# A change to a kernel

A Trainium2 kernel in raw Bass. Each change is traced through the code before it is run; then its result is given, and at the end why.

## The inputs

From the reference program:

~~~python
kernel_name = 'mk_prb_d1_jaxref_r4_488456'
_drawn_inputs = setup_inputs
def setup_inputs(seed: int=0):
    np.random.seed(seed)
    _w = jnp.asarray
    def _L0_attn_setup():
        import jax, jax.numpy as jnp
        import numpy as np
        B, L, D = (4, 1024, 256)
        LN_EPS = 1e-05
        SCAN_EPS = 1e-08
        key = jax.random.key(seed)
        ks = jax.random.split(key, 5)
        s = 1.0 / np.sqrt(D)
        return {'X': jax.random.normal(ks[0], (B, L, D), dtype=jnp.float32), 'Wa': jax.random.normal(ks[1], (D, D), dtype=jnp.float32) * s, 'ba': jnp.zeros((D,), dtype=jnp.float32), 'Wb': jax.random.normal(ks[2], (D, D), dtype=jnp.float32) * s, 'bb': jnp.zeros((D,), dtype=jnp.float32), 'Wc': jax.random.normal(ks[3], (D, D), dtype=jnp.float32) * s, 'bc': jnp.zeros((D,), dtype=jnp.float32), 'gamma': jnp.ones((D,), dtype=jnp.float32), 'beta': jnp.zeros((D,), dtype=jnp.float32), 'h0': jax.random.normal(ks[4], (1, D), dtype=jnp.float32)}
    _L0_attn_in = _L0_attn_setup()
    def _L0_ffn_setup():
        import jax, jax.numpy as jnp
        import numpy as np
        EMB = 256
        FF = 4 * EMB
        def _ternary(w):
            scale = jnp.maximum(jnp.mean(jnp.abs(w)), 1e-08)
            w_t = jnp.clip(jnp.round(w / scale), -1.0, 1.0)
            return w + jax.lax.stop_gradient(w_t - w)
        key = jax.random.key(seed)
        kx, k1, k2, kb1, kb2 = jax.random.split(key, 5)
        x = jax.random.normal(kx, (4, 512, EMB), dtype=jnp.float32)
        lim1 = 1.0 / np.sqrt(EMB)
        lim2 = 1.0 / np.sqrt(FF)
        W1 = jax.random.uniform(k1, (FF, EMB), jnp.float32, -lim1, lim1)
        b1 = jax.random.uniform(kb1, (FF,), jnp.float32, -lim1, lim1)
        W2 = jax.random.uniform(k2, (EMB, FF), jnp.float32, -lim2, lim2)
        b2 = jax.random.uniform(kb2, (EMB,), jnp.float32, -lim2, lim2)
        return {'x': x, 'W1': W1, 'b1': b1, 'W2': W2, 'b2': b2}
    _L0_ffn_in = _L0_ffn_setup()
    _d = {'L0_attn_X': _L0_attn_in['X'], 'L0_attn_Wa': _L0_attn_in['Wa'], 'L0_attn_ba': _L0_attn_in['ba'], 'L0_attn_Wb': _L0_attn_in['Wb'], 'L0_attn_bb': _L0_attn_in['bb'], 'L0_attn_Wc': _L0_attn_in['Wc'], 'L0_attn_bc': _L0_attn_in['bc'], 'L0_attn_gamma': _L0_attn_in['gamma'], 'L0_attn_beta': _L0_attn_in['beta'], 'L0_attn_h0': _L0_attn_in['h0'], 'L0_ffn_W1': _L0_ffn_in['W1'], 'L0_ffn_b1': _L0_ffn_in['b1'], 'L0_ffn_W2': _L0_ffn_in['W2'], 'L0_ffn_b2': _L0_ffn_in['b2']}
    _x0 = _d['L0_attn_X']
    _d['L0_attn_X'] = jax.random.normal(jax.random.fold_in(jax.random.key(seed), 1), (4, 1024, 256), dtype=_x0.dtype)
    del _x0
    return _d
def setup_inputs(seed=0):
    import zlib
    import numpy as np
    out = dict(_drawn_inputs(seed))
    spreads = {'L0_attn_ba': (0.0, 0.8),
     'L0_attn_bb': (0.0, 2.0),
     'L0_attn_bc': (0.0, 2.0),
     'L0_attn_gamma': (1.0, 0.6),
     'L0_attn_beta': (0.0, 0.8)}
    factors = {'L0_attn_Wa': 8.0,
     'L0_attn_Wb': 8.0,
     'L0_attn_Wc': 8.0,
     'L0_attn_h0': 39.373,
     'L0_ffn_b1': 24.272,
     'L0_ffn_b2': 64.0}
    for name, (base, spread) in spreads.items():
        noise = np.random.default_rng([zlib.crc32(name.encode()), seed]).standard_normal(out[name].shape)
        drawn = base * np.exp(spread * noise) if base else spread * noise
        out[name] = jnp.asarray(drawn.astype(out[name].dtype))
    for name, factor in factors.items():
        out[name] = (out[name] * factor).astype(out[name].dtype)
    return out
~~~

## The kernel

This version passes the check below. Parts that the changes do not touch are left out, as marked.

~~~python
from contextlib import ExitStack
import concourse.bass as bass
from concourse import mybir
P = 128
ALU = mybir.AluOpType
ACT = mybir.ActivationFunctionType
AXIS = mybir.AxisListType
F32 = mybir.dt.float32
F16 = mybir.dt.float16
LN_EPS = 1e-5
SCAN_EPS = 1e-8
TERNARY_EPS = 1e-8
ROW_SCALE = 2.0**10
WEIGHT_SCALE = 2.0**6
PROJ_SCALE = ROW_SCALE * WEIGHT_SCALE
LOG_FLOOR = 2.0**-63
ROUNDER = 1.5 * 2.0**23
G_BUFFERS = 5
PIECES = 4
def build(nc, X, Wa, ba, Wb, bb, Wc, bc, gamma, beta, h0, W1, b1, W2, b2, out):
    TILES, L, D = X.shape
    FF = W1.shape[0]
    SUBS = L // P
    KB = D // P
    FB = FF // P
    HALF = L // 2
    HSUBS = SUBS // 2
    NPROJ = 3 * KB
# ... lines 29 to 35 stand in the diff
    with ExitStack() as ctx:
        def sb(name, shape, dt=F32):
            return ctx.enter_context(nc.sbuf_tensor(name, shape, dt))
        def sem(name):
            return ctx.enter_context(nc.semaphore(name))
        slot = [ctx.enter_context(nc.psum_tensor(f"slot{i}", [P, L], F32)) for i in range(4)]
        rows = sb("rows", [P, TILES * SUBS * D])
        xn = sb("xn", [P, SUBS, D])
        zn = sb("zn", [P, SUBS, D])
# ... lines 45 to 48 left out
        x_hi = sb("x_hi", [P, SUBS, KB, P], F16)
        x_lo = sb("x_lo", [P, SUBS, KB, P], F16)
        z_hi = [sb(f"z_hi{i}", [P, SUBS, KB, P], F16) for i in range(2)]
        z_lo = [sb(f"z_lo{i}", [P, SUBS, KB, P], F16) for i in range(2)]
        gate = [sb(f"gate{i}", [P, KB, L]) for i in range(2)]
        keep = sb("keep", [P, KB, L])
        state = sb("state", [P, KB, L])
# ... lines 56 to 73 left out
        par = sb("par", [P, NPAR])
        par_scaled = sb("par_scaled", [P, NPROJ + KB])
# ... lines 76 to 82 stand in the diff
        table_probe = sb("table_probe", [P, 1])
        w_hi = sb("w_hi", [P, KB, NPROJ * P], F16)
        w_lo = sb("w_lo", [P, KB, NPROJ * P], F16)
        w1T = sb("w1T", [P, FB, KB, P], F16)
        w2T = sb("w2T", [P, FB, D], F16)
        def flat(t, a, b):
            return t[:, a:b, :].rearrange("p a b -> p (a b)")
        w_proj = flat(gelu, 0, 2)[:, 0:NPROJ * D].rearrange("p (j d) -> p j d", d=D)
        w1_rows = flat(g_hi, 0, 4).bitcast(F32)
        w1_tern = flat(g_lo, 0, 2)
# ... lines 93 to 99 stand in the diff
        par_loaded = sem("par_loaded")
        proj_loaded = [sem(f"proj_loaded{i}") for i in range(3)]
        w1_loaded = sem("w1_loaded")
        w2_loaded = [sem(f"w2_loaded{k}") for k in range(KB)]
        out_stored = sem("out_stored")
        pool_consts = sem("pool_consts")
# ... lines 106 to 108 left out
        gamma_ready = sem("gamma_ready")
        par_turned = sem("par_turned")
        par_ready = sem("par_ready")
        proj_turned = sem("proj_turned")
# ... lines 113 to 119 stand in the diff
        mean_abs = sem("mean_abs")
        mean_floored = sem("mean_floored")
# ... lines 122 to 128 stand in the diff
        bn_done = sem("bn_done")
        halves_done = sem("halves_done")
# ... lines 131 to 133 left out
        zero_placed = sem("zero_placed")
        xn_done = sem("xn_done")
        zn_done = sem("zn_done")
        residual_done = sem("residual_done")
        z_turned = sem("z_turned")
        z_hi_first = sem("z_hi_first")
        z_lo_first = sem("z_lo_first")
        x_turned = sem("x_turned")
        x_hi_first = sem("x_hi_first")
        x_lo_first = sem("x_lo_first")
# ... lines 144 to 146 left out
        x_lo_made = sem("x_lo_made")
        z_hi_turned = sem("z_hi_turned")
# ... lines 149 to 154 stand in the diff
        log_done = sem("log_done")
# ... lines 156 to 161 stand in the diff
        mixed_done = sem("mixed_done")
        up_summed = sem("up_summed")
# ... lines 164 to 169 left out
        def tile_rows(t, first, n):
            at = (t * SUBS + first) * D
            return rows[:, at:at + n * D]
        def last_block(t, s):
# ... lines 174 to 183 stand in the diff
        def _(sp):
            n = SUBS // PIECES
            for i in range(PIECES):
# ... lines 187 to 198 stand in the diff
                sp.dma_start(tile_rows(t, 0, SUBS).rearrange("p (s d) -> p s d", d=D),
                             x_rows[:, t]).then_inc(x_loaded[t], 16)
            def turn_z(t):
                for src, dst, made, turned in ((z_hi_rows, z_hi[t % 2], z_hi_made, z_hi_turned),
                                               (z_lo_rows, z_lo[t % 2], z_lo_made, z_lo_turned)):
                    sp.wait_ge(made, t)
                    if t >= 2:
                        sp.wait_ge(read_summed, KB * (t - 1))
                    sp.dma_start_transpose(dst[:].rearrange("p s k q -> p (s k) q"), src[:]).then_inc(turned, 16)
            def turn_x_part(t, src, dst, made, turned):
                sp.wait_ge(up_summed, FB * t)
                sp.wait_ge(made, t)
                sp.dma_start_transpose(dst[:].rearrange("p s k q -> p (s k) q"), src[:]).then_inc(turned, 16)
            def turn_x_hi(t):
                turn_x_part(t, x_hi_rows, x_hi, x_hi_made, x_hi_turned)
            def turn_x_lo(t):
                turn_x_part(t, x_lo_rows, x_lo, x_lo_made, x_lo_turned)
            def store(t, s0, n, done):
# ... lines 217 to 228 stand in the diff
                sp.dma_start_transpose(w2T[:, :, k * P:(k + 1) * P], w2_tern[:, k * FF:(k + 1) * FF]
                                       ).then_inc(w2_turned, 16)
# ... lines 231 to 245 left out
            sp.wait_ge(out_stored, 16 * (PAIRS * TILES + 1))
        @block.gpsimd
        def _(pool):
            nc.gpsimd.memset(ident[:], 0.0).then_inc(ident_started, 1)
            pool.wait_ge(ident_started, 1)
            nc.gpsimd.affine_select(out=ident[:], in_=ident[:], compare_op=ALU.not_equal, fill=1.0,
                                    base=0, pattern=[[-1, P]], channel_multiplier=1).then_inc(ident_made, 1)
# ... lines 253 to 259 stand in the diff
                                        ALU.pow).then_inc(rsqrts_done, 1)
            def second_norm(t):
                pool.wait_ge(rsqrts_done, t + 2)
                pool.wait_ge(moments_done, 4 * t + 8)
                if t == 1:
                    pool.wait_ge(z_turned, 2)
# ... lines 266 to 289 left out
            def ternary(m, rows_of, tern, rounded, done):
                pool.wait_ge(scale_ready, m + 1)
                for h in range(2):
                    w = rows_of[:, h * L:(h + 1) * L]
                    nc.gpsimd.tensor_scalar(w, w, per_scale[:, m:m + 1], ROUNDER, ALU.mult, ALU.add).then_inc(rounded, 1)
# ... lines 295 to 297 left out
                    nc.gpsimd.tensor_scalar(tern[:, h * L:(h + 1) * L], w, -ROUNDER, 1.0,
                                            ALU.add, ALU.mult).then_inc(done, 1)
            def low_gelu(t, f):
# ... lines 301 to 306 stand in the diff
                                        ALU.subtract).then_inc(g_lo_done, 1)
            pool.wait_ge(pool_consts, 1)
            norm_rsqrts(0, slice(0, HSUBS), 4)
            norm_rsqrts(0, slice(HSUBS, SUBS), 8)
            pool.wait_ge(zn_done, SUBS)
# ... lines 312 to 316 left out
            for t in range(TILES):
# ... lines 318 to 321 left out
                if t + 2 < TILES:
                    norm_rsqrts(t + 2, slice(0, SUBS), 4 * t + 16)
                    second_norm(t + 2)
                if t + 1 < TILES:
                    residuals(t + 1)
        @block.scalar
# ... lines 328 to 345 stand in the diff
                nc.scalar.activation(dst[:, h * HSUBS:(h + 1) * HSUBS].rearrange("p s k q -> p (s k q)"), src[:], ACT.Copy,
                                     scale=ROW_SCALE).then_inc(done, 1)
            def magnitude_sums(i, w, out, loaded):
                act.wait_ge(loaded, 16)
                if i:
# ... lines 351 to 372 stand in the diff
                nc.scalar.activation(keep[:, e, :], keep[:, e, :], ACT.Ln, bias=log_floor[:, 0:1],
                                     scale=1.0 / SCAN_EPS).then_inc(log_done, 1)
            def keeps(t):
# ... lines 376 to 381 stand in the diff
                    act.wait_ge(z_hi_turned, 16 * (t - 1))
                nc.scalar.activation(z_hi_rows[:], zn[:].rearrange("p s d -> p (s d)"), ACT.Copy,
                                     scale=ROW_SCALE).then_inc(z_hi_made, 1)
            def high_x(t):
                act.wait_ge(xn_done, SUBS * t + SUBS)
# ... lines 387 to 389 left out
                nc.scalar.activation(x_hi_rows[:], xn[:].rearrange("p s d -> p (s d)"), ACT.Copy,
                                     scale=ROW_SCALE).then_inc(x_hi_made, 1)
            def g_high(t, f):
                act.wait_ge(gelu_done, FB * t + f + 1)
                if t >= 1 and f == 0:
                    act.wait_ge(down_summed, PAIRS * t)
                nc.scalar.copy(g_hi[:, f, :], gelu[:, f % G_BUFFERS, :]).then_inc(g_hi_done, 1)
# ... lines 397 to 410 stand in the diff
                    n = FB * t + f - G_BUFFERS + 1
                    if n > 0:
# ... lines 413 to 421 stand in the diff
                    if t >= 1 and f == 4:
                        mixed(t, 0)
                g_high(t, FB - 1)
# ... lines 425 to 434 left out
        def _(pe):
            def half_subs(half):
                return slice(half * HSUBS, (half + 1) * HSUBS)
            def turn_weights(dst, i0, i1):
                n = (i1 - i0) * KB
                for i in range(i0, i1):
# ... lines 441 to 447 stand in the diff
                for s in range(HSUBS):
                    for k in range(KB):
                        mm = nc.tensor.transpose(dst[:, (s * KB + k) * P:(s * KB + k + 1) * P],
                                                 src[:, h * HSUBS + s, k * P:(k + 1) * P], ident[:])
                mm.then_inc(turned, 1)
            def average_magnitude(i0, i1, dst):
                pe.wait_ge(abs_summed, i1)
# ... lines 455 to 467 stand in the diff
                for n, (w, z, k) in enumerate(passes):
                    for half in range(2):
                        c = slice(half * HALF, (half + 1) * HALF)
                        mm = nc.tensor.matmul(dst[:, c], w[:, k, j * P:(j + 1) * P], z[:, half_subs(half), k, :],
# ... lines 472 to 487 stand in the diff
                    nc.tensor.matmul(slot[3][:, 0:D], still[:, 0:P], still, start=True, stop=True)
# ... lines 489 to 553 stand in the diff
                    mm = nc.tensor.matmul(block_sums(t, s)[:, e * P:(e + 1) * P], state[:, e, s * P:(s + 1) * P], ident[:],
                                          start=False, stop=(e == KB - 1), is_transpose=True, skip_group_check=True)
                return mm
# ... lines 557 to 560 left out
            def project_in(t, e):
                if e == 0:
                    pe.wait_ge(decay_done, KB * t + KB)
                else:
                    pe.wait_ge(state_done, KB * t + 1)
                project(t, in_slot, KB + e).then_inc(in_summed, 1)
            def project_read(t, e):
                if e == 0:
                    pe.wait_ge(gate_done, KB * t + 2)
                else:
                    pe.wait_ge(read_done, KB * t + 1)
                project(t, read_slot, 2 * KB + e).then_inc(read_summed, 1)
            def project_gates(t):
                pe.wait_ge(z_hi_turned, 16 * t)
# ... lines 575 to 581 stand in the diff
                    if t >= 1 and f == 1:
# ... lines 583 to 589 stand in the diff
                if 1 <= t < TILES - 1:
# ... lines 591 to 593 left out
                for h in range(2):
                    pe.wait_ge(gelu_done, FB * t + FB - 1 + h)
                    if last_block(t, (h + 1) * HSUBS - 1):
                        pe.wait_ge(state_done, KB * TILES)
                    for f in range(FB):
                        pe.wait_ge(g_hi_done, FB * t + f + 1)
# ... lines 600 to 613 left out
        def _(dve):
# ... lines 615 to 623 left out
            def moments(t, g, done, c=ALL):
# ... lines 625 to 640 left out
                nc.vector.tensor_scalar(with_eps[:, t, 1, c], var[:, t, c], 1.0 + LN_EPS, LN_EPS * LN_EPS,
                                        ALU.mult, ALU.add).then_inc(moments_done, 1)
            def norm(dst, which, t, s, done):
                nc.vector.tensor_scalar(dst[:, s, :], tile_rows(t, s, 1), minus_mean[:, t, s:s + 1],
                                        rsqrts[:, t, which, s:s + 1], ALU.add, ALU.mult).then_inc(done, 1)
            def first_norm(t):
                dve.wait_ge(rsqrts_done, t + 2)
                if t == 1:
                    dve.wait_ge(x_turned, 2)
                else:
                    dve.wait_ge(x_hi_made, t - 1)
                    dve.wait_ge(x_lo_made, t - 1)
# ... lines 653 to 662 stand in the diff
                dve.wait_ge(hi_done, h + 1)
                c = slice(h * HSUBS, (h + 1) * HSUBS)
                nc.vector.scalar_tensor_tensor(lo[:, c].rearrange("p s k q -> p (s k q)"), src[:], ROW_SCALE,
                                               hi[:, c].rearrange("p s k q -> p (s k q)"),
                                               ALU.mult, ALU.subtract).then_inc(done, 1)
            def low_rows(lo, hi, of, made, made_count, turned, turned_count, done):
# ... lines 669 to 671 left out
                nc.vector.scalar_tensor_tensor(lo[:], of[:].rearrange("p s d -> p (s d)"), ROW_SCALE, hi[:],
                                               ALU.mult, ALU.subtract).then_inc(done, 1)
            def low_z(t):
                low_rows(z_lo_rows, z_hi_rows, zn, z_hi_made, t, z_lo_turned, 16 * (t - 1), z_lo_made)
# ... lines 676 to 698 stand in the diff
                dve.wait_ge(mean_floored, m + 1)
# ... lines 700 to 727 stand in the diff
                dve.wait_ge(read_summed, n)
                nc.vector.scalar_tensor_tensor(state[:, e, :], read_slot[:],
                                               bias_scaled[:, 2 * KB + e:2 * KB + e + 1], state[:, e, :],
                                               ALU.add, ALU.mult).then_inc(read_done, 1)
# ... lines 732 to 743 left out
            nc.vector.tensor_scalar(gamma_scaled[:], slot[0][:, HALF:HALF + KB], WEIGHT_SCALE, None,
                                    ALU.mult).then_inc(gamma_ready, 1)
# ... lines 746 to 748 left out
            for h in range(2):
                dve.wait_ge(rsqrts_done, h + 1)
                for s in range(h * HSUBS, (h + 1) * HSUBS):
                    norm(zn, 1, 0, s, zn_done)
# ... lines 753 to 780 stand in the diff
                else:
# ... lines 782 to 828 left out
~~~

## The check

Each version is built for the chip and then run in the instruction-level simulator with its race detector on. The run must end, and the outputs must be finite and agree with the reference within bounds. A version can fail by a data race, a semaphore race, a deadlock, NaN or inf, wrong values, a read of memory that it has not written, or a refusal by the build. The simulator fills memory that was never written with NaN and refuses most reads of bytes that still belong to an earlier tile.

## Change 1, to the kernel above

~~~diff
--- before.py
+++ after.py
@@ -29,7 +29,7 @@
     BN = 6
     PAIRS = SUBS // 2
     assert L == 1024 and KB == 2 and FB == 8 and D == 2 * P and FF == L and TILES >= 3
-    PROJ_BIAS, STATE0, B2, BETA, B1 = 0, NPROJ, NPROJ + KB, NPROJ + 2 * KB, NPROJ + 3 * KB
+    PROJ_BIAS, STATE0, B2, B1 = 0, NPROJ, NPROJ + KB, NPROJ + 2 * KB
     NPAR = B1 + FB
     x_rows = X.rearrange("b (s p) d -> p b s d", p=P)
     out_rows = out.rearrange("b (s p) d -> p b s d", p=P)
@@ -76,7 +76,9 @@
         bias_gate = sb("bias_gate", [P, KB])
         bias_scaled = sb("bias_scaled", [P, NPROJ])
         gamma_scaled = sb("gamma_scaled", [P, KB])
-        ones = sb("ones", [P, 1])
+        state_doubled = sb("state_doubled", [P, KB])
+        beta_rows = sb("beta_rows", [P, D])
+        beta_sums = sb("beta_sums", [P, NPROJ])
         abs_sums = sb("abs_sums", [P, 1 + KB])
         scales = sb("scales", [P, 2])
         per_scale = sb("per_scale", [P, 2])
@@ -93,7 +95,7 @@
         magnitudes = flat(g_lo, 4, 6)
         w2_rows = flat(gate[1], 0, 2)
         w2_tern = flat(g_lo, 6, 8)
-        w_beta = flat(state, 0, 2)[:, 0:NPROJ * D].rearrange("p (k n) -> p k n", k=KB)
+        w_beta = flat(state, 0, 2)[:, 0:NPROJ * D].rearrange("p (j d) -> p j d", d=D)
         piece_loaded = [sem(f"piece_loaded{i}") for i in range(PIECES)]
         x_loaded = [sem(f"x_loaded{i}") for i in range(TILES)]
         gamma_loaded = sem("gamma_loaded")
@@ -113,7 +115,8 @@
         proj_hi = sem("proj_hi")
         proj_lo = sem("proj_lo")
         par_scaled_made = sem("par_scaled_made")
-        beta_weighted = sem("beta_weighted")
+        beta_loaded = sem("beta_loaded")
+        state_doubled_made = sem("state_doubled_made")
         beta_summed = sem("beta_summed")
         bias_ready = sem("bias_ready")
         abs_summed = sem("abs_summed")
@@ -122,7 +125,7 @@
         scale_ready = sem("scale_ready")
         w1_rounded = sem("w1_rounded")
         w1_ternary = sem("w1_ternary")
-        w1_turned = sem("w1_turned")
+        w1_turned = [sem(f"w1_turned{h}") for h in range(2)]
         w2_rounded = sem("w2_rounded")
         w2_ternary = sem("w2_ternary")
         w2_turned = sem("w2_turned")
@@ -149,6 +152,8 @@
         z_lo_turned = sem("z_lo_turned")
         x_hi_turned = sem("x_hi_turned")
         x_lo_turned = sem("x_lo_turned")
+        first_gate_summed = sem("first_gate_summed")
+        first_gate_done = sem("first_gate_done")
         gate_summed = sem("gate_summed")
         gate_done = sem("gate_done")
         decay_done = sem("decay_done")
@@ -156,6 +161,7 @@
         keep_done = sem("keep_done")
         in_summed = sem("in_summed")
         read_summed = sem("read_summed")
+        share_done = sem("share_done")
         term_done = sem("term_done")
         state_done = sem("state_done")
         read_done = sem("read_done")
@@ -174,10 +180,14 @@
             return t == TILES - 1 and s == SUBS - 1
         def block_sums(t, s):
             return slot[2][:, 0:D] if last_block(t, s) else pair_sums(s // 2)[:, s % 2 * D:(s % 2 + 1) * D]
-        def gate_slot(t, e):
-            return slot[e] if t == 0 else slot[2 + e]
+        def first_gate(h, e):
+            return slot[e][:, 0:HALF] if h == 0 else slot[2][:, e * HALF:(e + 1) * HALF]
+        def zero_column(t):
+            return slot[0 if t == 0 else 2][:, 0:1]
         in_slot, read_slot = slot[2], slot[3]
         x_turn_slot = (slot[3], slot[1])
+        turned_first = [slot[0][:, k * D:(k + 1) * D] for k in range(KB)]
+        turned_rest = [slot[k][:, HALF:L] for k in range(KB)]
         def pair_sums(i):
             return slot[i // 2][:, i % 2 * HALF:(i % 2 + 1) * HALF]
         @block.sync
@@ -187,12 +197,11 @@
                 sp.dma_start(tile_rows(0, i * n, n).rearrange("p (s d) -> p s d", d=D),
                              x_rows[:, 0, i * n:(i + 1) * n, :]).then_inc(piece_loaded[i], 16)
             sp.dma_start(w_proj[:, 0:KB, :], Wa.rearrange("(k p) d -> p k d", p=P)).then_inc(proj_loaded[0], 16)
-            sp.wait_ge(piece_loaded[PIECES - 2], 16)
-            sp.dma_start(w1_rows.rearrange("p (f d) -> p f d", d=D),
-                         W1.rearrange("(f p) d -> p f d", p=P)).then_inc(w1_loaded, 16)
             for i, w in ((1, Wb), (2, Wc)):
                 sp.dma_start(w_proj[:, i * KB:(i + 1) * KB, :],
                              w.rearrange("(k p) d -> p k d", p=P)).then_inc(proj_loaded[i], 16)
+            sp.dma_start(w1_rows.rearrange("p (f d) -> p f d", d=D),
+                         W1.rearrange("(f p) d -> p f d", p=P)).then_inc(w1_loaded, 16)
             for k in range(KB):
                 sp.dma_start(w2_rows[:, k * FF:(k + 1) * FF], W2[k * P:(k + 1) * P, :]).then_inc(w2_loaded[k], 16)
             def load_x(t):
@@ -217,12 +226,12 @@
                 sp.wait_ge(out_done, done)
                 sp.dma_start(out_rows[:, t, s0:s0 + n, :],
                              tile_rows(t, s0, n).rearrange("p (s d) -> p s d", d=D)).then_inc(out_stored, 16)
-            sp.wait_ge(proj_loaded[2], 16)
+            sp.wait_ge(w1_loaded, 16)
             load_x(1)
             for h in range(2):
                 sp.wait_ge(w1_ternary, h + 1)
                 sp.dma_start_transpose(w1T[:, h * FB // 2:(h + 1) * FB // 2].rearrange("p f k q -> p (f k) q"),
-                                       w1_tern[:, h * L:(h + 1) * L]).then_inc(w1_turned, 16)
+                                       w1_tern[:, h * L:(h + 1) * L]).then_inc(w1_turned[h], 16)
             load_x(2)
             for k in range(KB):
                 sp.wait_ge(w2_ternary, k + 1)
@@ -253,7 +262,6 @@
             nc.gpsimd.memset(minus_half[:], -0.5).then_inc(pool_consts, 1)
             nc.gpsimd.memset(averager[:], 1.0 / (FF * D)).then_inc(pool_consts, 1)
             nc.gpsimd.memset(log_floor[:], LOG_FLOOR).then_inc(pool_consts, 1)
-            nc.gpsimd.memset(ones[:], 1.0).then_inc(pool_consts, 1)
             def norm_rsqrts(t, c, done):
                 pool.wait_ge(moments_done, done)
                 nc.gpsimd.tensor_tensor(rsqrts[:, t, :, c], with_eps[:, t, :, c], minus_half[:, :, c],
@@ -301,6 +309,8 @@
                 pool.wait_ge(g_hi_done, FB * t + f + 1)
                 if t >= 1 and f == 0:
                     pool.wait_ge(down_summed, PAIRS * t)
+                if t == 0 and f < 2:
+                    pool.wait_ge(w1_turned[f], 16)
                 if t == 0 and f == 6:
                     pool.wait_ge(w2_turned, 16 * KB)
                 nc.gpsimd.tensor_tensor(g_lo[:, f, :], gelu[:, f % G_BUFFERS, :], g_hi[:, f, :],
@@ -328,18 +338,17 @@
         def _(act):
             act.dma_start(gamma_rows[:], gamma.rearrange("(k p) -> k p", p=P)).then_inc(gamma_loaded, 16)
             for at, v in ((PROJ_BIAS, ba), (PROJ_BIAS + KB, bb), (PROJ_BIAS + 2 * KB, bc),
-                          (STATE0, h0.rearrange("a d -> (a d)")), (B2, b2), (BETA, beta), (B1, b1)):
+                          (STATE0, h0.rearrange("a d -> (a d)")), (B2, b2), (B1, b1)):
                 n = v.shape[0] // P
                 act.dma_start(par_rows[at:at + n, :], v.rearrange("(k p) -> k p", p=P)).then_inc(par_loaded, 16)
+            act.dma_start(beta_rows[:], beta.rearrange("(a d) -> a d", a=1).broadcast_to([P, D])
+                          ).then_inc(beta_loaded, 16)
             act.wait_ge(pool_consts, 3)
             nc.scalar.activation(table_probe[:], log_floor[:], ACT.Sigmoid)
             def high_weights(src, j0, j1, n):
                 act.wait_ge(proj_turned, n)
-                width = (j1 - j0) * P
                 for k in range(KB):
-                    if n == 2 and k == KB - 1:
-                        act.wait_ge(beta_weighted, KB + 1)
-                    nc.scalar.activation(w_hi[:, k, j0 * P:j1 * P], src[:, k * width:(k + 1) * width], ACT.Copy,
+                    nc.scalar.activation(w_hi[:, k, j0 * P:j1 * P], src[k], ACT.Copy,
                                          scale=gamma_scaled[:, k:k + 1]).then_inc(proj_hi, 1)
             def high_first(h, turned, src, dst, done):
                 act.wait_ge(turned, h + 1)
@@ -351,22 +360,27 @@
                     act.wait_ge(abs_summed, 1)
                 nc.scalar.activation(out, w, ACT.Abs, accum_out=abs_sums[:, i:i + 1]).then_inc(abs_summed, 1)
             act.wait_ge(gamma_ready, 1)
-            high_weights(slot[0], 0, KB, 1)
+            high_weights(turned_first, 0, KB, 1)
             high_first(0, z_turned, slot[2], z_hi[0], z_hi_first)
             magnitude_sums(0, w1_rows, magnitudes, w1_loaded)
             high_first(1, z_turned, slot[3], z_hi[0], z_hi_first)
-            for k in range(KB):
-                half = slice(k * FF, (k + 1) * FF)
-                magnitude_sums(1 + k, w2_rows[:, half], magnitudes[:, half], w2_loaded[k])
-            high_weights(slot[2], KB, NPROJ, 2)
+            high_weights(turned_rest, KB, NPROJ, 2)
+            def first_gates():
+                act.wait_ge(bias_ready, 1)
+                for h in range(2):
+                    for e in range(KB):
+                        act.wait_ge(first_gate_summed, KB * h + e + 1)
+                        mm = nc.scalar.activation(gate[0][:, e, h * HALF:(h + 1) * HALF], first_gate(h, e), ACT.Sigmoid,
+                                                  bias=bias_gate[:, e:e + 1], scale=1.0 / PROJ_SCALE)
+                        mm.then_inc(gate_done if h == 1 else first_gate_done, 1)
             def gates(t):
                 for e in range(KB):
-                    act.wait_ge(gate_summed, KB * t + e + 1)
+                    act.wait_ge(gate_summed, KB * (t - 1) + e + 1)
                     if t == 1:
                         act.wait_ge(w2_ternary, 2)
                     if t >= 2:
                         act.wait_ge(state_done, KB * (t - 2) + e + 1)
-                    nc.scalar.activation(gate[t % 2][:, e, :], gate_slot(t, e)[:], ACT.Sigmoid, bias=bias_gate[:, e:e + 1],
+                    nc.scalar.activation(gate[t % 2][:, e, :], slot[2 + e][:], ACT.Sigmoid, bias=bias_gate[:, e:e + 1],
                                          scale=1.0 / PROJ_SCALE).then_inc(gate_done, 1)
             def log(t, e):
                 act.wait_ge(decay_done, KB * t + e + 1)
@@ -376,6 +390,9 @@
                 for e in range(KB):
                     act.wait_ge(log_done, KB * t + e + 1)
                     nc.scalar.activation(keep[:, e, :], keep[:, e, :], ACT.Sigmoid).then_inc(keep_done, 1)
+            def balance(e):
+                act.wait_ge(log_done, e + 1)
+                nc.scalar.activation(keep[:, e, :], keep[:, e, :], ACT.Tanh, scale=0.5).then_inc(keep_done, 1)
             def high_z(t):
                 act.wait_ge(zn_done, SUBS * t + SUBS)
                 if t >= 2:
@@ -397,14 +414,15 @@
             def mixed(t, e):
                 act.wait_ge(read_done, KB * t + e + 1)
                 nc.scalar.activation(state[:, e, :], state[:, e, :], ACT.Identity, bias=par[:, B2 + e:B2 + e + 1],
-                                     scale=1.0 / (PROJ_SCALE * PROJ_SCALE)).then_inc(mixed_done, 1)
-            act.wait_ge(bias_ready, 1)
-            gates(0)
+                                     scale=(0.5 if t == 0 else 1.0) / (PROJ_SCALE * PROJ_SCALE)).then_inc(mixed_done, 1)
+            first_gates()
             high_first(0, x_turned, x_turn_slot[0], x_hi, x_hi_first)
-            log(0, 0)
+            for k in range(KB):
+                half = slice(k * FF, (k + 1) * FF)
+                magnitude_sums(1 + k, w2_rows[:, half], magnitudes[:, half], w2_loaded[k])
             high_first(1, x_turned, x_turn_slot[1], x_hi, x_hi_first)
-            log(0, 1)
-            keeps(0)
+            for e in range(KB):
+                log(0, e)
             for t in range(TILES):
                 for f in range(FB):
                     act.wait_ge(up_summed, FB * t + f + 1)
@@ -413,9 +431,15 @@
                         act.wait_ge(g_lo_done, n)
                     nc.scalar.activation(gelu[:, f % G_BUFFERS, :], slot[f % 2][:], ACT.Gelu,
                                          bias=par[:, B1 + f:B1 + f + 1], scale=1.0 / ROW_SCALE).then_inc(gelu_done, 1)
-                    if f >= 1:
+                    if t == 0 and f < KB:
+                        balance(f)
+                    elif t == 0 and f < G_BUFFERS:
+                        g_high(t, f - KB)
+                        if f == G_BUFFERS - 1:
+                            g_high(t, f - 1)
+                    elif f >= 1:
                         g_high(t, f - 1)
-                    if t + 1 < TILES and f == (3 if t == 0 else 1):
+                    if t + 1 < TILES and f == (4 if t == 0 else 1):
                         high_z(t + 1)
                     if 1 <= t < TILES - 1 and f == 3:
                         high_x(t + 1)
@@ -441,7 +465,7 @@
                     pe.wait_ge(proj_loaded[i], 16)
                 for k in range(KB):
                     for j in range(n):
-                        mm = nc.tensor.transpose(dst[:, (k * n + j) * P:(k * n + j + 1) * P],
+                        mm = nc.tensor.transpose(dst[k][:, j * P:(j + 1) * P],
                                                  w_proj[:, i0 * KB + j, k * P:(k + 1) * P], ident[:])
                 mm.then_inc(proj_turned, 1)
             def turn_half(h, src, dst, turned):
@@ -455,13 +479,6 @@
                 for i in range(i0, i1):
                     mm = nc.tensor.matmul(dst, averager[:], abs_sums[:, i:i + 1], start=(i == i0), stop=(i == i1 - 1))
                 mm.then_inc(mean_abs, 1)
-            def sum_beta(dst, j0, j1):
-                pe.wait_ge(beta_weighted, KB if j0 == 0 else 2 * KB)
-                for j in range(j0, j1):
-                    for k in range(KB):
-                        mm = nc.tensor.matmul(dst[:, j - j0:j - j0 + 1], w_beta[:, k, j * P:(j + 1) * P], ones[:],
-                                              start=(k == 0), stop=(k == KB - 1))
-                mm.then_inc(beta_summed, 1)
             def project(t, dst, j):
                 hi, lo = z_hi[t % 2], z_lo[t % 2]
                 passes = [(w, z, k) for w, z in ((w_hi, hi), (w_lo, hi), (w_hi, lo)) for k in range(KB)]
@@ -472,16 +489,18 @@
                                               start=(n == 0), stop=(n == len(passes) - 1))
                 return mm
             def project_gates_half(h):
-                for e in range(KB):
-                    c = slice(h * HALF, (h + 1) * HALF)
-                    for n, (w, z) in enumerate(((w_hi, z_hi[0]), (w_lo, z_hi[0]), (w_hi, z_lo[0]))):
-                        if n == 2:
-                            pe.wait_ge(z_lo_first, h + 1)
+                for e, low_z in ((0, False), (1, False), (0, True), (1, True)):
+                    if low_z:
+                        pe.wait_ge(z_lo_first, h + 1)
+                    elif h == 1 and e == 1:
+                        pe.wait_ge(mean_floored, 1)
+                    for n, (w, z) in enumerate(((w_hi, z_lo[0]),) if low_z else ((w_hi, z_hi[0]), (w_lo, z_hi[0]))):
                         for k in range(KB):
-                            mm = nc.tensor.matmul(slot[e][:, c], w[:, k, e * P:(e + 1) * P], z[:, half_subs(h), k, :],
-                                                  start=(n == 0 and k == 0), stop=(n == 2 and k == KB - 1))
-                    if h == 1:
-                        mm.then_inc(gate_summed, 1)
+                            mm = nc.tensor.matmul(first_gate(h, e), w[:, k, e * P:(e + 1) * P], z[:, half_subs(h), k, :],
+                                                  start=(not low_z and n == 0 and k == 0), stop=(low_z and k == KB - 1),
+                                                  skip_group_check=True)
+                    if low_z:
+                        mm.then_inc(first_gate_summed, 1)
             def keep_warm(n):
                 still = averager[:].bitcast(F16)
                 for _ in range(n):
@@ -489,65 +508,67 @@
             pe.wait_ge(ident_made, 1)
             pe.wait_ge(gamma_loaded, 16)
             nc.tensor.transpose(slot[0][:, HALF:HALF + KB], gamma_rows[:], ident[0:KB, 0:KB]).then_inc(gamma_turned, 1)
-            pe.wait_ge(pool_consts, 4)
+            pe.wait_ge(pool_consts, 2)
             keep_warm(16)
-            turn_weights(slot[0], 0, 1)
+            turn_weights(turned_first, 0, 1)
             keep_warm(8)
-            pe.wait_ge(par_loaded, 16 * 7)
+            pe.wait_ge(par_loaded, 16 * 6)
             nc.tensor.transpose(slot[1][:, 0:NPAR], par_rows[:], ident[0:NPAR, 0:NPAR]).then_inc(par_turned, 1)
             pe.wait_ge(rsqrts_done, 1)
-            keep_warm(12)
-            for h in range(2):
-                pe.wait_ge(zn_done, HSUBS * (h + 1))
-                turn_half(h, zn, slot[2 + h], z_turned)
-                if h == 0:
-                    sum_beta(slot[1][:, HALF + KB:HALF + 2 * KB], 0, KB)
+            keep_warm(8)
+            pe.wait_ge(zn_done, HSUBS)
+            turn_half(0, zn, slot[2], z_turned)
+            pe.wait_ge(gamma_ready, 1)
+            turn_weights(turned_rest, 1, 3)
+            pe.wait_ge(zn_done, SUBS)
+            turn_half(1, zn, slot[3], z_turned)
             pe.wait_ge(proj_lo, KB)
             pe.wait_ge(par_ready, 1)
             pe.wait_ge(z_hi_first, 1)
             project_gates_half(0)
-            pe.wait_ge(bias_ready, 1)
-            average_magnitude(0, 1, slot[1][:, HALF:HALF + 1])
-            turn_weights(slot[2], 1, 3)
+            average_magnitude(0, 1, slot[2][:, HALF:HALF + 1])
             pe.wait_ge(z_hi_first, 2)
-            pe.wait_ge(mean_floored, 1)
             project_gates_half(1)
             pe.wait_ge(xn_done, HSUBS)
-            pe.wait_ge(z_lo_first, 2)
             turn_half(0, xn, x_turn_slot[0], x_turned)
-            pe.wait_ge(gate_done, 1)
+            pe.wait_ge(xn_done, SUBS)
+            pe.wait_ge(first_gate_done, KB)
+            pe.wait_ge(proj_lo, 2 * KB)
+            turn_half(1, xn, x_turn_slot[1], x_turned)
+            pe.wait_ge(gate_done, KB)
+            project(0, in_slot, KB).then_inc(in_summed, 1)
             average_magnitude(1, 1 + KB, slot[0][:, HALF:HALF + 1])
-            pe.wait_ge(proj_lo, 2 * KB)
-            pe.wait_ge(beta_weighted, 2 * KB)
-            project(0, in_slot, KB).then_inc(in_summed, 1)
-            pe.wait_ge(gate_done, 2)
-            pe.wait_ge(xn_done, SUBS)
-            turn_half(1, xn, x_turn_slot[1], x_turned)
-            pe.wait_ge(mean_floored, 2)
-            sum_beta(slot[0][:, HALF + KB:HALF + NPROJ], KB, NPROJ)
             pe.wait_ge(x_lo_first, 1)
             project(0, read_slot, 2 * KB).then_inc(read_summed, 1)
             def up(t, f):
                 if f < 2:
                     if t == 0:
-                        pe.wait_ge(w1_turned, 32)
-                        pe.wait_ge(x_lo_first, 2)
+                        pe.wait_ge(w1_turned[0], 16)
+                        pe.wait_ge(x_hi_first, 2)
                         if f == 0:
                             pe.wait_ge(decay_done, KB)
-                            pe.wait_ge(bias_ready, 2)
+                            pe.wait_ge(mean_floored, 2)
+                        else:
+                            pe.wait_ge(x_lo_first, 2)
                     else:
                         pe.wait_ge(x_hi_turned, 16 * t)
                         pe.wait_ge(x_lo_turned, 16 * t)
                         pe.wait_ge(out_done, PAIRS * (t - 1) + 2 * (f + 1))
                 else:
                     pe.wait_ge(gelu_done, FB * t + f - 1)
+                if t == 0 and f == FB // 2:
+                    pe.wait_ge(w1_turned[1], 16)
                 dst = slot[f % 2]
-                for k in range(KB):
-                    for n, xs in enumerate((x_hi, x_lo)):
-                        for half in range(2):
-                            c = slice(half * HALF, (half + 1) * HALF)
-                            mm = nc.tensor.matmul(dst[:, c], w1T[:, f, k, :], xs[:, half_subs(half), k, :],
-                                                  start=(k == 0 and n == 0), stop=(k == KB - 1 and n == 1))
+                passes = [(k, n) for k in range(KB) for n in range(2)]
+                if t == 0 and f == 0:
+                    passes = [(k, n) for n in range(2) for k in range(KB)]
+                for k, n in passes:
+                    if t == 0 and f == 0 and (k, n) == (0, 1):
+                        pe.wait_ge(x_lo_first, 2)
+                    for half in range(2):
+                        c = slice(half * HALF, (half + 1) * HALF)
+                        mm = nc.tensor.matmul(dst[:, c], w1T[:, f, k, :], (x_hi, x_lo)[n][:, half_subs(half), k, :],
+                                              start=(k == 0 and n == 0), stop=(k == KB - 1 and n == 1))
                 mm.then_inc(up_summed, 1)
             def turn_mixed(t, s):
                 for e in range(KB):
@@ -575,7 +596,7 @@
                 pe.wait_ge(z_lo_turned, 16 * t)
                 for e in range(KB):
                     pe.wait_ge((state_done, read_done)[e], KB * t)
-                    project(t, gate_slot(t, e), e).then_inc(gate_summed, 1)
+                    project(t, slot[2 + e], e).then_inc(gate_summed, 1)
             for t in range(TILES):
                 for f in range(FB):
                     up(t, f)
@@ -583,7 +604,7 @@
                         project_in(t, 0)
                     elif t >= 1 and f == 3:
                         project_read(t, 0)
-                    if f == (4 if t == 0 else 5):
+                    if f == 5:
                         project_in(t, 1)
                     if f == 5:
                         project_read(t, 1)
@@ -653,10 +674,9 @@
                 for s in range(SUBS):
                     norm(xn, 0, t, s, xn_done)
             def low_weights(src, j0, j1, n):
-                width = (j1 - j0) * P
                 for k in range(KB):
-                    dve.wait_ge(proj_hi, n + (KB if width < HALF else k + 1))
-                    nc.vector.scalar_tensor_tensor(w_lo[:, k, j0 * P:j1 * P], src[:, k * width:(k + 1) * width],
+                    dve.wait_ge(proj_hi, n + (KB if n == 0 else k + 1))
+                    nc.vector.scalar_tensor_tensor(w_lo[:, k, j0 * P:j1 * P], src[k],
                                                    gamma_scaled[:, k:k + 1], w_hi[:, k, j0 * P:j1 * P],
                                                    ALU.mult, ALU.subtract).then_inc(proj_lo, 1)
             def low_first(h, hi, lo, src, hi_done, done):
@@ -676,23 +696,21 @@
             def low_x(t):
                 dve.wait_ge(xn_done, SUBS * t + SUBS)
                 low_rows(x_lo_rows, x_hi_rows, xn, x_hi_made, t, x_lo_turned, 16 * (t - 1), x_lo_made)
-            def weigh_beta(src, j0, j1):
-                width = (j1 - j0) * P
-                if j0 == 0:
-                    dve.wait_ge(proj_hi, KB)
-                for k in range(KB) if j0 == 0 else reversed(range(KB)):
-                    if j0 > 0:
-                        dve.wait_ge(*((proj_hi, KB + 1) if k == 0 else (proj_turned, 2)))
-                    nc.vector.tensor_scalar(w_beta[:, k, j0 * P:j1 * P], src[:, k * width:(k + 1) * width],
-                                            par[:, BETA + k:BETA + k + 1], None, ALU.mult).then_inc(beta_weighted, 1)
-            def bias_of_gate(sums):
-                dve.wait_ge(beta_summed, 1)
-                nc.vector.tensor_tensor(bias_gate[:], sums, par[:, PROJ_BIAS:PROJ_BIAS + KB],
+            def sum_beta(j0, j1):
+                for j in range(j0, j1):
+                    if j % KB == 0:
+                        dve.wait_ge(proj_loaded[j // KB], 16)
+                    nc.vector.scalar_tensor_tensor(w_beta[:, j, :], w_proj[:, j, :], 1.0, beta_rows[:], ALU.mult, ALU.mult,
+                                                   accum_out=beta_sums[:, j:j + 1]).then_inc(beta_summed, 1)
+            def bias_of_gate():
+                dve.wait_ge(beta_summed, KB)
+                nc.vector.tensor_tensor(bias_gate[:], beta_sums[:, 0:KB], par[:, PROJ_BIAS:PROJ_BIAS + KB],
                                         ALU.add).then_inc(bias_ready, 1)
-            def biases_scaled(sums):
-                dve.wait_ge(beta_summed, 2)
-                nc.vector.scalar_tensor_tensor(bias_scaled[:, KB:NPROJ], sums, PROJ_SCALE, par_scaled[:, KB:NPROJ],
-                                               ALU.mult, ALU.add).then_inc(bias_ready, 1)
+            def biases_scaled():
+                dve.wait_ge(beta_summed, NPROJ)
+                dve.wait_ge(par_scaled_made, 1)
+                nc.vector.scalar_tensor_tensor(bias_scaled[:, KB:NPROJ], beta_sums[:, KB:NPROJ], PROJ_SCALE,
+                                               par_scaled[:, KB:NPROJ], ALU.mult, ALU.add).then_inc(bias_ready, 1)
             def scale(m, mean):
                 dve.wait_ge(mean_abs, m + 1)
                 nc.vector.tensor_scalar(scales[:, m:m + 1], mean, TERNARY_EPS, None, ALU.max).then_inc(mean_floored, 1)
@@ -700,28 +718,37 @@
                 nc.vector.reciprocal(per_scale[:, m:m + 1], scales[:, m:m + 1]).then_inc(scale_ready, 1)
             def place_zero(t):
                 dve.wait_ge(gate_done, KB * t + 1)
-                nc.vector.memset(gate_slot(t, 0)[:, 0:1], 0.0).then_inc(zero_placed, 1)
+                nc.vector.memset(zero_column(t), 0.0).then_inc(zero_placed, 1)
                 dve.wait_ge(zero_placed, t + 1)
             def decay(t, e):
                 dve.wait_ge(gate_done, KB * t + e + 1)
                 if t >= 1:
                     dve.wait_ge(term_done, KB * (t - 1) + e + 1)
                 nc.vector.tensor_tensor_scan(keep[:, e, :], gate[t % 2][:, e, :],
-                                             gate_slot(t, 0)[:, 0:1].broadcast_to([P, L]), 1.0,
+                                             zero_column(t).broadcast_to([P, L]), 1.0,
                                              ALU.mult, ALU.add).then_inc(decay_done, 1)
             def term(t, e):
                 n = KB * t + e + 1
                 dve.wait_ge(in_summed, n)
                 dve.wait_ge(keep_done, n)
-                nc.vector.scalar_tensor_tensor(in_slot[:], in_slot[:], bias_scaled[:, KB + e:KB + e + 1],
-                                               keep[:, e, :], ALU.add, ALU.mult).then_inc(term_done, 1)
+                bias = bias_scaled[:, KB + e:KB + e + 1]
+                if t == 0:
+                    nc.vector.scalar_tensor_tensor(keep[:, e, :], in_slot[:], bias, keep[:, e, :],
+                                                   ALU.add, ALU.mult).then_inc(share_done, 1)
+                    dve.wait_ge(share_done, e + 1)
+                    nc.vector.scalar_tensor_tensor(in_slot[:], in_slot[:], bias, keep[:, e, :],
+                                                   ALU.add, ALU.add).then_inc(term_done, 1)
+                else:
+                    nc.vector.scalar_tensor_tensor(in_slot[:], in_slot[:], bias, keep[:, e, :],
+                                                   ALU.add, ALU.mult).then_inc(term_done, 1)
             def advance(t, e):
                 n = KB * t + e + 1
                 dve.wait_ge(term_done, n)
                 if t >= 1:
                     dve.wait_ge(down_summed, PAIRS * t)
-                nc.vector.tensor_tensor_scan(state[:, e, :], gate[t % 2][:, e, :], in_slot[:],
-                                             par_scaled[:, STATE0 + e:STATE0 + e + 1], ALU.mult, ALU.add).then_inc(state_done, 1)
+                state0 = state_doubled[:, e:e + 1] if t == 0 else par_scaled[:, STATE0 + e:STATE0 + e + 1]
+                nc.vector.tensor_tensor_scan(state[:, e, :], gate[t % 2][:, e, :], in_slot[:], state0,
+                                             ALU.mult, ALU.add).then_inc(state_done, 1)
             def read(t, e):
                 n = KB * t + e + 1
                 dve.wait_ge(state_done, n)
@@ -753,28 +780,31 @@
                 if h == 0:
                     dve.wait_ge(par_turned, 1)
                     nc.vector.tensor_copy(par[:], slot[1][:, 0:NPAR]).then_inc(par_ready, 1)
-                    dve.wait_ge(par_ready, 1)
-                    weigh_beta(slot[0], 0, KB)
-            low_weights(slot[0], 0, KB, 0)
-            bias_of_gate(slot[1][:, HALF + KB:HALF + 2 * KB])
+                    dve.wait_ge(beta_loaded, 16)
+                    sum_beta(0, KB)
+            low_weights(turned_first, 0, KB, 0)
             low_first(0, z_hi[0], z_lo[0], slot[2], z_hi_first, z_lo_first)
+            dve.wait_ge(par_ready, 1)
+            bias_of_gate()
+            sum_beta(KB, NPROJ)
+            scale(0, slot[2][:, HALF:HALF + 1])
+            low_first(1, z_hi[0], z_lo[0], slot[3], z_hi_first, z_lo_first)
+            low_weights(turned_rest, KB, NPROJ, KB)
+            place_zero(0)
+            decay(0, 0)
+            low_first(0, x_hi, x_lo, x_turn_slot[0], x_hi_first, x_lo_first)
+            scale(1, slot[0][:, HALF:HALF + 1])
+            decay(0, 1)
+            low_first(1, x_hi, x_lo, x_turn_slot[1], x_hi_first, x_lo_first)
             nc.vector.tensor_scalar(par_scaled[:], par[:, PROJ_BIAS:STATE0 + KB], PROJ_SCALE, None,
                                     ALU.mult).then_inc(par_scaled_made, 1)
-            low_first(1, z_hi[0], z_lo[0], slot[3], z_hi_first, z_lo_first)
-            scale(0, slot[1][:, HALF:HALF + 1])
-            weigh_beta(slot[2], KB, NPROJ)
-            low_weights(slot[2], KB, NPROJ, KB)
-            place_zero(0)
-            decay(0, 0)
-            scale(1, slot[0][:, HALF:HALF + 1])
-            decay(0, 1)
-            low_first(0, x_hi, x_lo, x_turn_slot[0], x_hi_first, x_lo_first)
-            low_first(1, x_hi, x_lo, x_turn_slot[1], x_hi_first, x_lo_first)
-            dve.wait_ge(par_scaled_made, 1)
-            biases_scaled(slot[0][:, HALF + KB:HALF + NPROJ])
+            nc.vector.tensor_scalar(state_doubled[:], par[:, STATE0:STATE0 + KB], 2.0 * PROJ_SCALE, None,
+                                    ALU.mult).then_inc(state_doubled_made, 1)
+            biases_scaled()
             statistics(1)
             moments(1, 2, 2 * SUBS)
             dve.wait_ge(bias_ready, 2)
+            dve.wait_ge(state_doubled_made, 1)
             for t in range(TILES):
                 if t >= 1:
                     finish(t - 1, PAIRS - 1)
~~~

### Trace

1. Hunks in order.
- Parameters: BETA leaves, so PROJ_BIAS=0, STATE0=6, B2=8, B1=10, NPAR=18.
- SBUF: `state_doubled`, `beta_rows`, `beta_sums` replace `ones`; `w_beta` becomes six [P,256] blocks over `state`.
- Semaphores: `beta_loaded`, `state_doubled_made`, `first_gate_*` and `share_done` are added, and `w1_turned` is split in two.
- PSUM: `first_gate`, `zero_column`, `turned_first` and `turned_rest` are added.
- SP: the W1 load moves later, and `load_x(1)` waits on `w1_loaded`.
- Pool: `ones` leaves; `low_gelu` waits on `w1_turned[f]` for f<2.
- ACT: beta DMA, `first_gates`, `balance`, and a new order.
- PE: `sum_beta` leaves; new gate order, turn order and `up` waits.
- DVE: `sum_beta` by accumulation, a two-step `term` at t=0, a doubled start state, and a new order.

2. Counts. The rows are ba, bb, bc, h0, b2, b1: six DMAs, which matches `par_loaded, 16 * 6`. Columns 10..17 hold b1, and `par_scaled` takes 0..7, eight columns, its declared width. Pool consts in printed order are minus_half 1, averager 2, log_floor 3. PE uses only averager and waits 2; ACT uses log_floor and waits 3.

3. Is the new beta sum the same quantity? `w_proj[:, j, :]` has output row j*128+p on partition p, with d along the free axis. Multiplying by `beta_rows` and summing gives sum_d W[o,d]*beta[d]. The old matmul of transposed W scaled by beta against ones gave the same [P,1] column. `beta_rows` is a DMA whose source repeats over 128 partitions, which the Trainium skill allows for a source. `dve.wait_ge(beta_loaded, 16)` and the `proj_loaded` waits at j=0,2,4 precede the reads. `w_beta` uses 1536 of 2048 floats. The skill says a Vector op with an accumulator output is two instructions; readers of `beta_sums` wait `beta_summed` at 2 or 6. Whether the builder's `accum_out` sums here is not printed; a sum is the natural reading.

4. Could gelu overwrite `w_proj` while `sum_beta` reads it? Gelu f=0 waits `up_summed` 1; `up(0,0)` waits `decay_done` 2. On the DVE queue `decay(0,1)` stands after `sum_beta(KB, NPROJ)`, and DVE is strict FIFO. The PE transposes precede `up` on PE. The later `state` scan by DVE follows `biases_scaled`, which waits `beta_summed` 6.

5. PSUM at start-up. Each slot has two banks of 512 columns.
- `turned_first`: slot0 bank 0, 2x256 columns. `turned_rest`: bank 1 of slot0 and slot1, four blocks each. Gamma in slot0 bank 1 is protected by `pe.wait_ge(gamma_ready, 1)`.
- par is in slot1 bank 0; `par_ready` is awaited before `project_gates_half(0)`.
- Half 0 writes slot0 bank 0 and slot1 bank 0 after `proj_lo` 2, which follows `proj_hi` 2, so both readers are finished.
- `average_magnitude(0,1)` writes slot2 bank 1, formerly z turn 0. PE already waited `z_hi_first` 1 and, for the low pass, `z_lo_first` 1.
- Half 1, e=0 writes slot2 bank 0; e=1 writes bank 1 only after `mean_floored` 1.

6. Are the interleaved accumulation groups broken? Order: e0 high, e1 high, e0 low, e1 low. Each e has its own bank, so a start flag in one does not clear the other; low passes use start=False on their own bank. Six products per group, as before. ACT reads e=0 while PE accumulates e=1, in another slot (h=0) or another bank (h=1).

7. Turns of x. Slot3 was z turn 1; `z_hi_first` 2 and, in the half-1 low pass, `z_lo_first` 2 come first. Slot1 needs the bank 0 gate read and bank 1 weights: `first_gate_done` 2 and `proj_lo` 4 are awaited. `project(0, in_slot)` rewrites slot2 after `gate_done` 2. The mean goes to slot0 bank 1, freed by `proj_lo` 4, while the decay reads the zero in slot0 bank 0. `read_slot` waits `x_lo_first` 1.

8. `place_zero(0)` waits `gate_done` 1, issued by (h=1,e=0), after both h=0 gates on ACT. ACT's strict FIFO closes the unwaited h=0 writes of `gate[0]` and the slot0 read. For t>=1 the zero is again slot2. `gate_done` still gains two per tile; `gate_summed` now starts at t=1 and `KB*(t-1)+e+1` starts at 1.

9. Deadlock? DVE: z low 0, bias, sums, scale 0 (PE mean after half 0), z low 1, rest weights, zero, decay 0, x low 0, scale 1, decay 1, x low 1. Scale 1 needs `abs_summed` 3: ACT reaches it after gates and x high 0, which need PE's x turn 0. PE gets from there to the mean with `gate_done` 2, `proj_lo` 4 and x turn 1, none needing scale 1. ACT's logs need decay 1 and 2; these precede no ACT wait of DVE's. Then `up(0,0)` proceeds, gelu 0, `balance(0)`, and `term(0,0)` gets `keep_done` 1. No cycle in printed lines.

10. Does the split W1 turn expose aliased bytes? `w1_rows` is g_hi rows 0..3: half 0 on rows 0,1, half 1 on rows 2,3. PE starts after `w1_turned[0]` only. ACT at t=0: f=2 copies row 0, f=3 row 1, f=4 rows 2 and 3, f=5 row 4, f=6 row 5, f=7 row 6, then row 7. Rows 0,1 are safe by `w1_turned[0]`. Row 2 follows gelu 4, hence `up(0,4)`, which waits `w1_turned[1]`. `w1_tern` rows 0,1 of g_lo are held by `pool.wait_ge(w1_turned[f], 16)`. Gelu 5 reuses buffer 0 after `g_lo_done` 1; row 0 was copied at f=2, so Pool can supply it.

11. `up` in slot0: `decay_done` 2 frees bank 0, `mean_floored` 2 bank 1. For f=0 the order is hi k0,k1, then the `x_lo_first` 2 wait, lo k0,k1; start and stop fall on first and last. For f=1 `x_lo_first` 2 comes before slot1 is written.

12. Arithmetic at t=0. tanh(y/2)=2*sigmoid(y)-1. The first op stores (in+b)*tanh in keep, `share_done` is awaited, and the second gives (in+b)+that, twice the old term. The start state is doubled by `2.0 * PROJ_SCALE`, so every state and read product doubles, and `mixed` halves with 0.5. Each batch tile restarts at h0, so no doubling leaks. For y near -43 the sum cancels to zero within rounding. Each op has one PSUM tensor input. `balance` awaits `log_done`; later `decay(1,e)` awaits `term_done`.

13. Weighing. The riskiest access is `g_high(0,2)` over the second W1 half, closed by `pe.wait_ge(w1_turned[1], 16)` ahead of gelu 4. What remains open is the meaning of `accum_out` on this vector op and the left-out Pool order. No printed line leads to a failure, so the forecast is a pass.

Verdict before the run: it passes the check (chance of passing: 83 in 100).

### Result

The version passed the check. It also gave the right result on a Trainium2 chip.

## Why change 1 passed

A near version failed with a semaphore race:

~~~text
SemaphoreRace: SP (I-67) increments semaphore 138:w1_turned from 16 to 32 and is not ordered after PE (I-806)'s wait for it >= 16, which can be met by SP (I-65) (incremented it to 16) and also by this update: on hardware the wait may pass after either.
~~~

From that version to this one:

~~~diff
--- before.py
+++ after.py
@@ -126,5 +126,5 @@
         w1_rounded = sem("w1_rounded")
         w1_ternary = sem("w1_ternary")
-        w1_turned = sem("w1_turned")
+        w1_turned = [sem(f"w1_turned{h}") for h in range(2)]
         w2_rounded = sem("w2_rounded")
         w2_ternary = sem("w2_ternary")
@@ -232,5 +232,5 @@
                 sp.wait_ge(w1_ternary, h + 1)
                 sp.dma_start_transpose(w1T[:, h * FB // 2:(h + 1) * FB // 2].rearrange("p f k q -> p (f k) q"),
-                                       w1_tern[:, h * L:(h + 1) * L]).then_inc(w1_turned, 16)
+                                       w1_tern[:, h * L:(h + 1) * L]).then_inc(w1_turned[h], 16)
             load_x(2)
             for k in range(KB):
@@ -310,4 +310,6 @@
                 if t >= 1 and f == 0:
                     pool.wait_ge(down_summed, PAIRS * t)
+                if t == 0 and f < 2:
+                    pool.wait_ge(w1_turned[f], 16)
                 if t == 0 and f == 6:
                     pool.wait_ge(w2_turned, 16 * KB)
@@ -542,5 +544,5 @@
                 if f < 2:
                     if t == 0:
-                        pe.wait_ge(w1_turned, 16)
+                        pe.wait_ge(w1_turned[0], 16)
                         pe.wait_ge(x_hi_first, 2)
                         if f == 0:
@@ -556,5 +558,5 @@
                     pe.wait_ge(gelu_done, FB * t + f - 1)
                 if t == 0 and f == FB // 2:
-                    pe.wait_ge(w1_turned, 32)
+                    pe.wait_ge(w1_turned[1], 16)
                 dst = slot[f % 2]
                 passes = [(k, n) for k in range(KB) for n in range(2)]
~~~

The riskiest place is the early start of `up(0,0)`: PE now goes on after the first half of `w1T` alone, while SP may already have issued the second half's transpose. SP waits only on `w1_ternary, h + 1` between the two, not on completion of the first.

In the near version both transposes added 16 to a single `w1_turned`, and PE waited for 16. The message says that wait may be met by SP I-65 or also by I-67, so it proves nothing about which half landed. The rule comes from the message; the Trainium skill's DMA page supports it: two DMAs in flight sharing a semaphore can pass a wait early, through the later one's partial increments. Harm on a chip from the near version is not run.

Here `w1_turned = [sem(f"w1_turned{h}") for h in range(2)]` gives each half its own count. `pe.wait_ge(w1_turned[0], 16)` stands before f=0 and f=1, and `pe.wait_ge(w1_turned[1], 16)` before f=4.

The added `pool.wait_ge(w1_turned[f], 16)` matters for f=1: `low_gelu(0, 1)` writes `g_lo` row 1, the source of the second transpose, and no printed PE wait covers that row so early. That this hazard would have been reported in the near version is likely, not run.

The trace in hindsight. Step 10 decided it, with the correct rows and waits for both halves. It treats only the bytes, though: no step asks whether one shared count could be met by either transpose; step 1 merely lists `w1_turned` as split.

Step 9 is false at "these precede no ACT wait of DVE's": after the decays DVE waits on ACT for `x_hi_first`, and after the logs `term` waits for `keep_done`. Its conclusion of no cycle stands, since `x_hi_first` needs no log and `keep_done` comes after `up(0,0)`.

Step 3 guessed that `accum_out` sums; the right result supports this. Step 13's doubt about the left-out Pool order is settled for this version.

To carry over. When a consumer is changed to start after the first of two DMAs that share a semaphore, check whether the later DMA's increments can also meet the lower wait, and which bytes the later DMA still reads.
